# Finer-grained partner loads for the second tile, each shift group with its own semaphore

A Trainium2 kernel in raw Bass, reviewed for correctness before it was run.

## The reference

~~~python
import numpy as np
import jax
import jax.numpy as jnp
def _softmax(x, axis=-1):
    return jax.nn.softmax(x, axis=axis)
def _gelu(x):
    return jax.nn.gelu(x, approximate=True)
def _silu(x):
    return jax.nn.silu(x)
def _sigmoid(x):
    return jax.nn.sigmoid(x)
def _layernorm(x, axis=-1, eps=1e-05):
    m = jnp.mean(x, axis=axis, keepdims=True)
    v = jnp.var(x, axis=axis, keepdims=True)
    return (x - m) / jnp.sqrt(v + eps)
def _scatter_add(tgt, idx, src, axis=0):
    return tgt.at[idx].add(src)
def _segment_sum(src, seg, n):
    return jax.ops.segment_sum(src, seg, n)
kernel_name = 'mk_dlrm_tower_d1_rec_r8_eb191a'
def setup_inputs(seed: int=0):
    np.random.seed(seed)
    _w = jnp.asarray
    def _rec_inputs():
        import jax
        import jax.numpy as jnp
        _tk = jax.random.key(seed)
        dense_ctx = jax.random.normal(jax.random.fold_in(_tk, 190), (1024, 16), jnp.float32)
        ids = jnp.stack([jax.random.randint(jax.random.fold_in(_tk, 200 + f), (1024,), 0, v, jnp.int32) for f, v in enumerate([12500, 12500, 125000, 12500, 1000, 1250, 1250, 12500, 1250, 12500, 125000, 125000, 12500, 1000, 125000, 125000, 125000, 1000, 125000, 1250, 1250, 12500, 1000, 1000, 1000, 1000, 12500, 125000, 1250, 125000, 1000, 1250, 1000, 12500, 12500, 12500, 1250, 1250, 125000])], axis=1)
        tbl_0 = 0.05 * jax.random.normal(jax.random.fold_in(_tk, 500 + 0), (12500, 16), jnp.float32)
        tbl_1 = 0.05 * jax.random.normal(jax.random.fold_in(_tk, 500 + 1), (12500, 16), jnp.float32)
        tbl_2 = 0.05 * jax.random.normal(jax.random.fold_in(_tk, 500 + 2), (125000, 16), jnp.float32)
        tbl_3 = 0.05 * jax.random.normal(jax.random.fold_in(_tk, 500 + 3), (12500, 16), jnp.float32)
        tbl_4 = 0.05 * jax.random.normal(jax.random.fold_in(_tk, 500 + 4), (1000, 16), jnp.float32)
        tbl_5 = 0.05 * jax.random.normal(jax.random.fold_in(_tk, 500 + 5), (1250, 16), jnp.float32)
        tbl_6 = 0.05 * jax.random.normal(jax.random.fold_in(_tk, 500 + 6), (1250, 16), jnp.float32)
        tbl_7 = 0.05 * jax.random.normal(jax.random.fold_in(_tk, 500 + 7), (12500, 16), jnp.float32)
        tbl_8 = 0.05 * jax.random.normal(jax.random.fold_in(_tk, 500 + 8), (1250, 16), jnp.float32)
        tbl_9 = 0.05 * jax.random.normal(jax.random.fold_in(_tk, 500 + 9), (12500, 16), jnp.float32)
        tbl_10 = 0.05 * jax.random.normal(jax.random.fold_in(_tk, 500 + 10), (125000, 16), jnp.float32)
        tbl_11 = 0.05 * jax.random.normal(jax.random.fold_in(_tk, 500 + 11), (125000, 16), jnp.float32)
        tbl_12 = 0.05 * jax.random.normal(jax.random.fold_in(_tk, 500 + 12), (12500, 16), jnp.float32)
        tbl_13 = 0.05 * jax.random.normal(jax.random.fold_in(_tk, 500 + 13), (1000, 16), jnp.float32)
        tbl_14 = 0.05 * jax.random.normal(jax.random.fold_in(_tk, 500 + 14), (125000, 16), jnp.float32)
        tbl_15 = 0.05 * jax.random.normal(jax.random.fold_in(_tk, 500 + 15), (125000, 16), jnp.float32)
        tbl_16 = 0.05 * jax.random.normal(jax.random.fold_in(_tk, 500 + 16), (125000, 16), jnp.float32)
        tbl_17 = 0.05 * jax.random.normal(jax.random.fold_in(_tk, 500 + 17), (1000, 16), jnp.float32)
        tbl_18 = 0.05 * jax.random.normal(jax.random.fold_in(_tk, 500 + 18), (125000, 16), jnp.float32)
        tbl_19 = 0.05 * jax.random.normal(jax.random.fold_in(_tk, 500 + 19), (1250, 16), jnp.float32)
        tbl_20 = 0.05 * jax.random.normal(jax.random.fold_in(_tk, 500 + 20), (1250, 16), jnp.float32)
        tbl_21 = 0.05 * jax.random.normal(jax.random.fold_in(_tk, 500 + 21), (12500, 16), jnp.float32)
        tbl_22 = 0.05 * jax.random.normal(jax.random.fold_in(_tk, 500 + 22), (1000, 16), jnp.float32)
        tbl_23 = 0.05 * jax.random.normal(jax.random.fold_in(_tk, 500 + 23), (1000, 16), jnp.float32)
        tbl_24 = 0.05 * jax.random.normal(jax.random.fold_in(_tk, 500 + 24), (1000, 16), jnp.float32)
        tbl_25 = 0.05 * jax.random.normal(jax.random.fold_in(_tk, 500 + 25), (1000, 16), jnp.float32)
        tbl_26 = 0.05 * jax.random.normal(jax.random.fold_in(_tk, 500 + 26), (12500, 16), jnp.float32)
        tbl_27 = 0.05 * jax.random.normal(jax.random.fold_in(_tk, 500 + 27), (125000, 16), jnp.float32)
        tbl_28 = 0.05 * jax.random.normal(jax.random.fold_in(_tk, 500 + 28), (1250, 16), jnp.float32)
        tbl_29 = 0.05 * jax.random.normal(jax.random.fold_in(_tk, 500 + 29), (125000, 16), jnp.float32)
        tbl_30 = 0.05 * jax.random.normal(jax.random.fold_in(_tk, 500 + 30), (1000, 16), jnp.float32)
        tbl_31 = 0.05 * jax.random.normal(jax.random.fold_in(_tk, 500 + 31), (1250, 16), jnp.float32)
        tbl_32 = 0.05 * jax.random.normal(jax.random.fold_in(_tk, 500 + 32), (1000, 16), jnp.float32)
        tbl_33 = 0.05 * jax.random.normal(jax.random.fold_in(_tk, 500 + 33), (12500, 16), jnp.float32)
        tbl_34 = 0.05 * jax.random.normal(jax.random.fold_in(_tk, 500 + 34), (12500, 16), jnp.float32)
        tbl_35 = 0.05 * jax.random.normal(jax.random.fold_in(_tk, 500 + 35), (12500, 16), jnp.float32)
        tbl_36 = 0.05 * jax.random.normal(jax.random.fold_in(_tk, 500 + 36), (1250, 16), jnp.float32)
        tbl_37 = 0.05 * jax.random.normal(jax.random.fold_in(_tk, 500 + 37), (1250, 16), jnp.float32)
        tbl_38 = 0.05 * jax.random.normal(jax.random.fold_in(_tk, 500 + 38), (125000, 16), jnp.float32)
        _rk = jax.random.fold_in(_tk, 7)
        W_top1 = 0.05 * jax.random.normal(jax.random.fold_in(_tk, 801), (400, 512), jnp.float32)
        W_top2 = 0.0441942 * jax.random.normal(jax.random.fold_in(_tk, 802), (512, 256), jnp.float32)
        W_top3 = 0.0625 * jax.random.normal(jax.random.fold_in(_tk, 803), (256, 1), jnp.float32)
        b_top1 = jnp.zeros((512,), jnp.float32)
        b_top2 = jnp.zeros((256,), jnp.float32)
        return (dense_ctx, ids, tbl_0, tbl_1, tbl_2, tbl_3, tbl_4, tbl_5, tbl_6, tbl_7, tbl_8, tbl_9, tbl_10, tbl_11, tbl_12, tbl_13, tbl_14, tbl_15, tbl_16, tbl_17, tbl_18, tbl_19, tbl_20, tbl_21, tbl_22, tbl_23, tbl_24, tbl_25, tbl_26, tbl_27, tbl_28, tbl_29, tbl_30, tbl_31, tbl_32, tbl_33, tbl_34, tbl_35, tbl_36, tbl_37, tbl_38, W_top1, b_top1, W_top2, b_top2, W_top3)
    dense_ctx, ids, tbl_0, tbl_1, tbl_2, tbl_3, tbl_4, tbl_5, tbl_6, tbl_7, tbl_8, tbl_9, tbl_10, tbl_11, tbl_12, tbl_13, tbl_14, tbl_15, tbl_16, tbl_17, tbl_18, tbl_19, tbl_20, tbl_21, tbl_22, tbl_23, tbl_24, tbl_25, tbl_26, tbl_27, tbl_28, tbl_29, tbl_30, tbl_31, tbl_32, tbl_33, tbl_34, tbl_35, tbl_36, tbl_37, tbl_38, W_top1, b_top1, W_top2, b_top2, W_top3 = _rec_inputs()
    def _L0_rec_setup():
        import jax, jax.numpy as jnp
        import numpy as np
        B, F0, D = (256, 39, 16)
        CROSS = [128, 128, 128]
        key = jax.random.key(seed)
        k0, k1, k2, k3 = jax.random.split(key, 4)
        inputs = jax.random.normal(k0, (B, F0, D), dtype=jnp.float32)
        f0 = jax.random.normal(k1, (F0 * F0, CROSS[0]), dtype=jnp.float32) * 0.05
        f1 = jax.random.normal(k2, (CROSS[0] * F0, CROSS[1]), dtype=jnp.float32) * 0.05
        f2 = jax.random.normal(k3, (CROSS[1] * F0, CROSS[2]), dtype=jnp.float32) * 0.05
        return {'inputs': inputs, 'f0': f0, 'f1': f1, 'f2': f2}
    _L0_rec_all = _L0_rec_setup()
    _L0_rec_in = {k: v for k, v in _L0_rec_all.items() if k in ('f0', 'f1', 'f2')}
    del _L0_rec_all
    return {'dense_ctx': dense_ctx, 'ids': ids, 'tbl_0': tbl_0, 'tbl_1': tbl_1, 'tbl_2': tbl_2, 'tbl_3': tbl_3, 'tbl_4': tbl_4, 'tbl_5': tbl_5, 'tbl_6': tbl_6, 'tbl_7': tbl_7, 'tbl_8': tbl_8, 'tbl_9': tbl_9, 'tbl_10': tbl_10, 'tbl_11': tbl_11, 'tbl_12': tbl_12, 'tbl_13': tbl_13, 'tbl_14': tbl_14, 'tbl_15': tbl_15, 'tbl_16': tbl_16, 'tbl_17': tbl_17, 'tbl_18': tbl_18, 'tbl_19': tbl_19, 'tbl_20': tbl_20, 'tbl_21': tbl_21, 'tbl_22': tbl_22, 'tbl_23': tbl_23, 'tbl_24': tbl_24, 'tbl_25': tbl_25, 'tbl_26': tbl_26, 'tbl_27': tbl_27, 'tbl_28': tbl_28, 'tbl_29': tbl_29, 'tbl_30': tbl_30, 'tbl_31': tbl_31, 'tbl_32': tbl_32, 'tbl_33': tbl_33, 'tbl_34': tbl_34, 'tbl_35': tbl_35, 'tbl_36': tbl_36, 'tbl_37': tbl_37, 'tbl_38': tbl_38, 'W_top1': W_top1, 'b_top1': b_top1, 'W_top2': W_top2, 'b_top2': b_top2, 'W_top3': W_top3, 'L0_rec_f0': _L0_rec_in['f0'], 'L0_rec_f1': _L0_rec_in['f1'], 'L0_rec_f2': _L0_rec_in['f2']}
def reference(dense_ctx, ids, tbl_0, tbl_1, tbl_2, tbl_3, tbl_4, tbl_5, tbl_6, tbl_7, tbl_8, tbl_9, tbl_10, tbl_11, tbl_12, tbl_13, tbl_14, tbl_15, tbl_16, tbl_17, tbl_18, tbl_19, tbl_20, tbl_21, tbl_22, tbl_23, tbl_24, tbl_25, tbl_26, tbl_27, tbl_28, tbl_29, tbl_30, tbl_31, tbl_32, tbl_33, tbl_34, tbl_35, tbl_36, tbl_37, tbl_38, W_top1, b_top1, W_top2, b_top2, W_top3, L0_rec_f0, L0_rec_f1, L0_rec_f2):
    import jax
    import jax.numpy as jnp
    def _L0_rec_ref(inputs, f0, f1, f2):
        import jax, jax.numpy as jnp
        import numpy as np
        B, F0, D = (256, 39, 16)
        CROSS = [128, 128, 128]
        filters = [f0, f1, f2]
        x0 = inputs
        xk = inputs
        outs = []
        for W in filters:
            b, f, d = x0.shape
            g = xk.shape[1]
            z = jnp.einsum('bfd,bgd->bfgd', x0, xk).reshape(b, f * g, d)
            cur = jnp.einsum('bpd,pm->bmd', z, W)
            outs.append(cur)
            xk = cur
        result = jnp.concatenate(outs, axis=1)
        return jnp.sum(result, axis=-1)
    e = jnp.stack([tbl_0[ids[:, 0]], tbl_1[ids[:, 1]], tbl_2[ids[:, 2]], tbl_3[ids[:, 3]], tbl_4[ids[:, 4]], tbl_5[ids[:, 5]], tbl_6[ids[:, 6]], tbl_7[ids[:, 7]], tbl_8[ids[:, 8]], tbl_9[ids[:, 9]], tbl_10[ids[:, 10]], tbl_11[ids[:, 11]], tbl_12[ids[:, 12]], tbl_13[ids[:, 13]], tbl_14[ids[:, 14]], tbl_15[ids[:, 15]], tbl_16[ids[:, 16]], tbl_17[ids[:, 17]], tbl_18[ids[:, 18]], tbl_19[ids[:, 19]], tbl_20[ids[:, 20]], tbl_21[ids[:, 21]], tbl_22[ids[:, 22]], tbl_23[ids[:, 23]], tbl_24[ids[:, 24]], tbl_25[ids[:, 25]], tbl_26[ids[:, 26]], tbl_27[ids[:, 27]], tbl_28[ids[:, 28]], tbl_29[ids[:, 29]], tbl_30[ids[:, 30]], tbl_31[ids[:, 31]], tbl_32[ids[:, 32]], tbl_33[ids[:, 33]], tbl_34[ids[:, 34]], tbl_35[ids[:, 35]], tbl_36[ids[:, 36]], tbl_37[ids[:, 37]], tbl_38[ids[:, 38]]], axis=1)
    z = _L0_rec_ref(e, L0_rec_f0, L0_rec_f1, L0_rec_f2)
    z = z.reshape(z.shape[0], -1)
    h = jnp.concatenate([z, dense_ctx], axis=1)
    h = jnp.maximum(h @ W_top1 + b_top1, 0.0)
    h = jnp.maximum(h @ W_top2 + b_top2, 0.0)
    y = h @ W_top3
    return y
_drawn_inputs = setup_inputs
def setup_inputs(seed=0):
    import zlib
    import numpy as np
    out = dict(_drawn_inputs(seed))
    spreads = {'b_top1': (0.0, 0.566), 'b_top2': (0.0, 0.1)}
    factors = {'tbl_0': 4.454,
     'tbl_1': 4.719,
     'tbl_2': 4.728,
     'tbl_3': 5.007,
     'tbl_4': 4.876,
     'tbl_5': 4.884,
     'tbl_6': 4.847,
     'tbl_7': 4.815,
     'tbl_8': 4.935,
     'tbl_9': 4.569,
     'tbl_10': 5.1,
     'tbl_11': 4.552,
     'tbl_12': 4.261,
     'tbl_13': 4.464,
     'tbl_14': 4.4,
     'tbl_15': 4.824,
     'tbl_16': 5.047,
     'tbl_17': 4.797,
     'tbl_18': 5.097,
     'tbl_19': 4.865,
     'tbl_20': 4.922,
     'tbl_21': 4.914,
     'tbl_22': 4.447,
     'tbl_23': 4.604,
     'tbl_24': 4.557,
     'tbl_25': 4.516,
     'tbl_26': 4.786,
     'tbl_27': 5.022,
     'tbl_28': 4.66,
     'tbl_29': 4.95,
     'tbl_30': 4.858,
     'tbl_31': 4.302,
     'tbl_32': 4.796,
     'tbl_33': 4.766,
     'tbl_34': 4.292,
     'tbl_35': 4.626,
     'tbl_36': 4.879,
     'tbl_37': 4.841,
     'tbl_38': 4.907,
     'L0_rec_f1': 5.15,
     'L0_rec_f2': 8.0}
    for name, (base, spread) in spreads.items():
        noise = np.random.default_rng([zlib.crc32(name.encode()), seed]).standard_normal(out[name].shape)
        drawn = base * np.exp(spread * noise) if base else spread * noise
        out[name] = jnp.asarray(drawn.astype(out[name].dtype))
    for name, factor in factors.items():
        out[name] = (out[name] * factor).astype(out[name].dtype)
    return out
~~~

## The kernel before

This version passed the check below.

Parts that the change does not touch are left out, as marked.

~~~python
import concourse.bass as bass
from concourse import mybir
from contextlib import ExitStack
FP32 = mybir.dt.float32
F32R = mybir.dt.float32r
I32 = mybir.dt.int32
ALU = mybir.AluOpType
ACT = mybir.ActivationFunctionType
AX = mybir.AxisListType
B, F, D, H = 1024, 39, 16, 128
N1, N2, ND = 512, 256, 16
P = 128
BLK_B = P // D
TILE_B = 4 * BLK_B
QUADS = B // P
TILES, BLOCKS = 4, 16
COLS = 4 * P
REP = 3
FX = F + 1
SPARE = P - REP * F
PAIRK = 7
FULL = PAIRK - 1
WHOLE_SHIFTS = REP * FULL
END_FIELDS, END_SHIFTS = 10, 4
END = END_FIELDS * END_SHIFTS
LAST_ROWS = REP * END
X_AT = 320
X_LOADS, END_LOADS, WIDE_STORES, DIAG_LOADS = REP + 1, REP, 2, BLK_B
PARTNER_LOADS, LATE_LOADS = REP + 1, REP + 1 + REP
PIECES = 10
A_PIECES = [0, 2, 4, 6, 8]
D_PIECES = [1, 3, 5, 7, 9]
D_OPS = sum(min(4, F - 4 * q) for q in D_PIECES)
PARTS = 4 * len(A_PIECES)
WARM_UP = 14
TREE = 3
BANKS = 4
class Steps:
    def __init__(self, begin, lag):
        self.pair = [begin + 4 * k for k in range(PAIRK)]
        self.high = [x + 1 for x in self.pair]
        self.low = [x + 2 for x in self.pair]
        self.sum = [x + lag for x in self.pair]
        self.x_bank = begin - 2
        self.x_end = self.pair[FULL - 1] + 2
        self.cur1 = self.sum[-1] + 1
LATE = PAIRK // 2
S_USUAL, S_BEGIN = Steps(3, 7), Steps(8, 5)
S_X = 17
G_LAG = 4
G_STEP = {10 * n + 42: (0, n) for n in range(2, BLOCKS - G_LAG)}
# ... lines 52 to 59 left out
S_Y = 159
Q_HALVE, Q_FINISH, Q_HIGH, Q_LOW = 7, 8, 9, 7
S_X_HIGH, S_X_LOW = 20, 28
LAST_HALVE, LAST_FINISH = [1, 7], [2, 8]
CURS = 3
FIELDS = 4
GATHERS = (F + FIELDS - 1) // FIELDS
WIDE = F + 20
def rows_of(k):
    return P if k < FULL else LAST_ROWS
def g_made(u, at):
    late = [s for s, (back, _) in G_STEP.items() if s < at and (back == 0 or u > 0)]
    return max(0, u * BLOCKS - G_LAG) + len(late)
def x_turned(u, at):
    return min(QUADS * TILES, u * TILES + 1 + len([i for i in range(TILES) if 4 * PIECES * i + S_X <= at]))
def cin_kernel(nc, t, out):
    ctx = ExitStack()
    with ctx:
        def sb(name, shape, dt=FP32):
            return ctx.enter_context(nc.sbuf_tensor(name, shape, dt))
        def bank(name):
            return ctx.enter_context(nc.psum_tensor(name, [P, 512], FP32))
        def sem(name):
            return ctx.enter_context(nc.semaphore(name))
        ident = sb("ident", [P, P])
        w0_hi = sb("w0_hi", [P, PAIRK, H], F32R)
        w0_lo = sb("w0_lo", [P, PAIRK, H], F32R)
        take_low = sb("take_low", [P, 2])
        w1_hi = sb("w1_hi", [P, F * H], F32R)
# ... lines 89 to 101 left out
        x_rep = [sb(f"x_rep{i}", [P, COLS]) for i in range(2)]
        x_stack = sb("x_stack", [REP * F, 2 * P])
        x_end = [sb(f"x_end{i}", [LAST_ROWS, COLS]) for i in range(2)]
        partners = [sb(f"partners{i}", [P, PAIRK, COLS]) for i in range(2)]
        pairs_hi = [sb(f"pairs_hi{i}", [P, COLS], F32R) for i in range(2)]
        pairs_lo = [sb(f"pairs_lo{i}", [P, COLS], F32R) for i in range(2)]
# ... lines 108 to 116 left out
        G = sb("G", [P, TILES, FX, TILE_B])
# ... lines 118 to 126 left out
        gx_bank = bank("gx_bank")
        x_turns = [gx_bank[:, X_AT:X_AT + REP * F], gx_bank[:, X_AT + REP * F:X_AT + 4 * F]]
        h_sums = [cur1_bank[:, m * P:(m + 1) * P] for m in range(N1 // P)]
        h1_last = [pieces[m][:, 0:P] for m in range(N1 // P)]
        h2_last = [pairs[:, 0:P], gx_bank[:, 0:P]]
        w0_raw = partners[1][:, 0:2, :].rearrange("p j c -> p (j c)")[:, 0:PAIRK * H].rearrange(
            "p (k m) -> p k m", m=H)
        w0_swapped = partners[1][:, 2:4, :].rearrange("p j c -> p (j c)")[:, 0:PAIRK * H].rearrange(
            "p (k m) -> p k m", m=H)
        w1_raw = [(parts[i][:, 0:n, :], slice(i * PARTS * H, (i * PARTS + n) * H))
                  for i, n in ((0, PARTS), (1, F - PARTS))]
        shift_rows = G[:].rearrange("p t f b -> p (t f b)")[:, 0:PAIRK * P].rearrange("p (k r) -> p k r", r=P)
        first_banks = pieces + [x_bank, pairs, gx_bank]
        first_pairs = partners[0]
        spare_rows = x_diag[1][:].rearrange("p n e b f -> p (n e b f)")
        first_hi = [pairs_hi[0][:], pairs_hi[1][:], cur1_hi[1][:], spare_rows[:, 0:COLS]]
        first_lo = [pairs_lo[0][:], pairs_lo[1][:], cur1_lo[1][:], spare_rows[:, COLS:2 * COLS]]
        x_wide = t["x_wide"]
        const_loaded = sem("const_loaded")
        w0_loaded = sem("w0_loaded")
        w1_loaded = [sem(f"w1_loaded{i}") for i in range(2)]
        top_loaded = sem("top_loaded")
        ids_loaded = sem("ids_loaded")
        first_row_loaded = sem("first_row_loaded")
        w0_summed = sem("w0_summed")
        w0_hi_ready = sem("w0_hi_ready")
        w0_lo_ready = sem("w0_lo_ready")
        w1_hi_ready = sem("w1_hi_ready")
        w1_lo_ready = sem("w1_lo_ready")
        gathered = [sem(f"gathered{i}") for i in range(2)]
        rows_ready = sem("rows_ready")
        ones_set = sem("ones_set")
        x_rep_loaded = [sem(f"x_rep_loaded{i}") for i in range(2)]
        x_stack_loaded = sem("x_stack_loaded")
        x_end_loaded = [sem(f"x_end_loaded{i}") for i in range(2)]
        transposed = sem("transposed")
        x_cols_ready = sem("x_cols_ready")
        x_bank_ready = sem("x_bank_ready")
        first_partners = sem("first_partners")
        rows_stored = sem("rows_stored")
        wide_stored = sem("wide_stored")
        partners_loaded = [sem(f"partners_loaded{i}") for i in range(2)]
        partners_late = [sem(f"partners_late{i}") for i in range(2)]
        pairs_ready = sem("pairs_ready")
        pairs_hi_ready = sem("pairs_hi_ready")
        pairs_lo_ready = sem("pairs_lo_ready")
        pairs_used = sem("pairs_used")
        cur1_hi_ready = sem("cur1_hi_ready")
        cur1_lo_ready = sem("cur1_lo_ready")
        sum1_ready = sem("sum1_ready")
        l2d_ready = sem("l2d_ready")
        l2a_ready = sem("l2a_ready")
        acc_done = sem("acc_done")
        prod_done = sem("prod_done")
        tree_done = sem("tree_done")
        halved = sem("halved")
        cur2_ready = sem("cur2_ready")
        cur2_hi_ready = sem("cur2_hi_ready")
        cur2_lo_ready = sem("cur2_lo_ready")
        x_hi_ready = sem("x_hi_ready")
        x_lo_ready = sem("x_lo_ready")
        diag_cleared = sem("diag_cleared")
        x_diag_loaded = [sem(f"x_diag_loaded{i}") for i in range(2)]
        g_ready = sem("g_ready")
        g_copied = sem("g_copied")
        l3_ready = sem("l3_ready")
        l3_copied = sem("l3_copied")
        h1_ready = sem("h1_ready")
        h1_copied = sem("h1_copied")
        h2_ready = sem("h2_ready")
        h2_copied = sem("h2_copied")
        last_added = sem("last_added")
        sum2_last = sem("sum2_last")
        h1_last_ready = sem("h1_last_ready")
        h1_last_act = sem("h1_last_act")
        h1_last_dve = sem("h1_last_dve")
        h2_last_ready = sem("h2_last_ready")
        h2_last_act = sem("h2_last_act")
        h2_last_dve = sem("h2_last_dve")
        y_ready = sem("y_ready")
        y_copied = sem("y_copied")
        out_stored = sem("out_stored")
        block = ctx.enter_context(nc.Block())
# ... lines 210 to 220 left out
        def _(sp):
# ... lines 222 to 238 left out
                sp.dma_start(some, src[TILE_B:P, 0, :]).then_inc(wide_stored, 16)
                more = bass.AP(flat.tensor, flat.offset + (F + FIELDS) * COLS, [[D, P], [FIELDS * COLS, 4], [1, D]])
                sp.dma_start(more, src[:, 1:5, :]).then_inc(wide_stored, 16)
            def load_x(tile, i):
                wait(sp, pairs_ready, (tile - 1) * PAIRK)
                wait(sp, x_cols_ready, tile - 1)
                sp.wait_ge(rows_stored, (tile + 1) * 16)
                first = x_wide[bass.ds(tile, 1), 0:F, :].rearrange("o r c -> (o r) c")
                for r in range(REP):
                    sp.dma_start(x_rep[i % 2][r * F:(r + 1) * F, :], first).then_inc(x_rep_loaded[i % 2], 16)
                sp.dma_start(x_rep[i % 2][REP * F:P, :], first[0:SPARE, :]).then_inc(x_rep_loaded[i % 2], 16)
            def load_stack(tile):
                wait(sp, transposed, tile)
                first = x_wide[bass.ds(tile, 1), 0:F, :].rearrange("o r c -> (o r) c")
                for r in range(REP):
                    sp.dma_start(x_stack[r * F:(r + 1) * F, 0:P], first[:, r * P:(r + 1) * P]
                                 ).then_inc(x_stack_loaded, 16)
                sp.dma_start(x_stack[0:F, P:2 * P], first[:, REP * P:4 * P]).then_inc(x_stack_loaded, 16)
            def load_end(tile, i):
                first = x_wide[bass.ds(tile, 1), 0:F, :].rearrange("o r c -> (o r) c")
                end = first[SPARE:SPARE + 1, :]
                src = bass.AP(end.tensor, end.offset, [[0, END_SHIFTS], [COLS, END_FIELDS], [1, COLS]])
                for r in range(REP):
                    sp.dma_start(x_end[i % 2][r * END:(r + 1) * END, :], src).then_inc(x_end_loaded[i % 2], 16)
            def load_partners(tile, i, a, b, loaded):
                if tile == 2 and a == 0:
                    sp.wait_ge(pairs_lo_ready, PAIRK)
                sp.wait_ge(wide_stored, (tile + 1) * WIDE_STORES * 16)
                flat = x_wide[bass.ds(tile, 1), :, :]
                for r in range(REP):
                    src = bass.AP(flat.tensor, flat.offset + (r + a * REP) * COLS,
                                  [[COLS, F], [REP * COLS, b - a], [1, COLS]])
                    sp.dma_start(partners[i % 2][r * F:(r + 1) * F, a:b, :], src).then_inc(loaded[i % 2], 16)
                src = bass.AP(flat.tensor, flat.offset + (WHOLE_SHIFTS + a) * COLS,
                              [[COLS, SPARE], [COLS, b - a], [1, COLS]])
                sp.dma_start(partners[i % 2][REP * F:P, a:b, :], src).then_inc(loaded[i % 2], 16)
            def load_late(tile, i):
                load_end(tile, i)
                load_partners(tile, i, LATE, FULL, partners_late)
                flat = x_wide[bass.ds(tile, 1), :, :]
                src = bass.AP(flat.tensor, flat.offset + (SPARE + WHOLE_SHIFTS) * COLS,
                              [[COLS, END_SHIFTS], [COLS, END_FIELDS], [1, COLS]])
                for r in range(REP):
                    sp.dma_start(partners[i % 2][r * END:(r + 1) * END, FULL, :], src
                                 ).then_inc(partners_late[i % 2], 16)
            def load_diag(tile, i, half):
                split, used = value(sp, tile + 1), value(sp, (tile - 1) * 4 + 2 * half + 2)
                sp.wait_ge(x_lo_ready, split)
                if isinstance(tile, int) and tile == 0:
                    sp.wait_ge(diag_cleared, half + 1)
                else:
                    sp.wait_ge(g_ready, used)
                for b in range(BLK_B):
                    at = slice(b * D, (b + 1) * D)
                    sp.dma_start(x_diag[half][at, :, :, b, :].bitcast(FP32), x_split[i % 2][at, 2 * half:2 * half + 2].bitcast(FP32)
                                 ).then_inc(x_diag_loaded[half], 16)
            store_tile(0, 0)
            load_x(0, 0)
            load_stack(0)
            load_end(0, 0)
            sp.wait_ge(wide_stored, WIDE_STORES * 16)
            store_tile(1, 1)
            load_x(1, 1)
            sp.wait_ge(w0_lo_ready, 1)
            sp.wait_ge(cur1_hi_ready, 1)
            load_partners(1, 1, 0, LATE, partners_loaded)
            load_late(1, 1)
            load_stack(1)
            def quad(u, first, last):
                for i in range(TILES):
                    tile, ahead = u * TILES + i, not (last and i >= TILES - 2)
                    if ahead:
                        store_tile(tile + 2, (i + 2) % TILES)
                    load_diag(tile, i, 0)
                    if ahead:
                        load_x(tile + 2, (i + 2) % TILES)
                        load_partners(tile + 2, (i + 2) % TILES, 0, LATE, partners_loaded)
                        load_late(tile + 2, (i + 2) % TILES)
                    if ahead:
                        load_stack(tile + 2)
                    load_diag(tile, i, 1)
                    if first and i == 0:
                        load_top()
            def load_top():
                sp.dma_start(w2[:], t["w2"].rearrange("(f g) m -> g f m", g=H)).then_inc(top_loaded, 16)
                sp.dma_start(wt1[:], t["wt1"].rearrange("(k p) n -> p k n", p=P)).then_inc(top_loaded, 16)
                sp.dma_start(wt2[:], t["wt2"].rearrange("(k p) n -> p k n", p=P)).then_inc(top_loaded, 16)
                sp.dma_start(wt3[:], t["wt3"]).then_inc(top_loaded, 16)
                sp.dma_start(bt1[:], t["bt1"]).then_inc(top_loaded, 16)
                sp.dma_start(bt2[:], t["bt2"]).then_inc(top_loaded, 16)
                sp.dma_start(dense[:], t["dense"]).then_inc(top_loaded, 16)
            over_quads(sp, quad)
            sp.wait_ge(y_copied, QUADS)
            sp.dma_start(out, y).then_inc(out_stored, 16)
            sp.wait_ge(out_stored, 16)
        @block.gpsimd
        def _(pool):
            def find_rows(tile, i):
                wait(pool, gathered[i % 2], value(pool, (tile - i % 2) * GATHERS * 8))
                wait(pool, rows_stored, (tile - 1) * 16)
                wait(pool, wide_stored, (tile - 1) * WIDE_STORES * 16)
                pool.tensor_tensor(rows[i % 2][:], ids[:, bass.ds(tile, 1), :].rearrange("p o j -> p (o j)"),
                                   first_row[:], ALU.add).then_inc(rows_ready, 1)
                pool.wait_ge(rows_ready, value(pool, tile + 1))
            def gather(tile, i, j):
                pool.indirect_dma_start(
                    emb[i % 2][:, j, :], None, t["table"],
                    bass.IndirectOffsetOnAxis(ap=rows[i % 2][:, j:j + 1], axis=0)).then_inc(gathered[i % 2], 16)
# ... lines 347 to 376 left out
            def quad(u, first, last):
                for n in range(BLOCKS):
                    i, k = n // 4, n % 4
                    tile = u * TILES + i + 3
                    if first and i == 0:
                        add_parts(u, n)
                        if k == 1:
                            pool.memset(x_diag[1][:].bitcast(FP32), 0.0).then_inc(diag_cleared, 1)
                    if not (last and i >= 1):
                        for j in range(GATHERS * k // 4, GATHERS * (k + 1) // 4):
                            gather(tile, i + 3, j)
                    if k == 3 and not last:
                        find_rows(tile + 1, i + 4)
                    if last and n == BLOCKS - 1:
                        add_last_parts()
                    elif not (first and i == 0):
                        add_parts(u, n)
            over_quads(pool, quad)
        @block.scalar
        def _(act):
# ... lines 397 to 424 left out
            def copy_x_rep(tile, i):
                act.wait_ge(x_rep_loaded[i % 2], (tile - i % 2) * 8 * X_LOADS + 16 * X_LOADS)
                act.wait_ge(pairs_ready, tile * PAIRK)
                nc.scalar.activation(x_bank[:], x_rep[i % 2][:], ACT.Copy).then_inc(x_bank_ready, 1)
            def copy_x_end(tile, i):
                act.wait_ge(x_end_loaded[i % 2], (tile - i % 2) * 8 * END_LOADS + 16 * END_LOADS)
                act.wait_ge(pairs_ready, tile * PAIRK + FULL)
                nc.scalar.activation(x_bank[0:LAST_ROWS, :], x_end[i % 2][:], ACT.Copy).then_inc(x_bank_ready, 1)
            def take_first_high(k):
                rows = rows_of(k)
                act.wait_ge(pairs_ready, k + 1)
                wait(act, pairs_used, k - len(first_hi) + 1)
                nc.scalar.activation(first_hi[k % len(first_hi)][0:rows, :], first_pairs[0:rows, k, :], ACT.Copy
                                     ).then_inc(pairs_hi_ready, 1)
            def take_pairs_high(tile, i, k):
                g, buf, rows = tile * PAIRK + k, (i * PAIRK + k) % 2, rows_of(k)
                act.wait_ge(pairs_ready, g + 1)
                wait(act, pairs_used, g - 1)
                nc.scalar.activation(pairs_hi[buf][0:rows, :], pairs[0:rows, :], ACT.Copy).then_inc(pairs_hi_ready, 1)
            def copy_cur1_hi(tile, i):
                act.wait_ge(pairs_used, (tile + 1) * PAIRK)
                wait(act, l2d_ready, (tile - 1) * 4 * len(D_PIECES))
                nc.scalar.activation(cur1_hi[i % 2][:], cur1_bank[:], ACT.Copy).then_inc(cur1_hi_ready, 1)
# ... lines 448 to 478 left out
            act.wait_ge(w0_summed, 1)
            nc.scalar.activation(w0_hi[:, 0:FULL, :], w0_raw[:, 0:FULL, :], ACT.Copy)
            nc.scalar.activation(w0_lo[:, FULL, :], w0_raw[:, FULL, :], ACT.Copy).then_inc(w0_hi_ready, 1)
            for (part, cols), loaded in zip(w1_raw, w1_loaded):
                act.wait_ge(loaded, 16)
                nc.scalar.activation(w1_hi[:, cols], part.rearrange("p f m -> p (f m)"), ACT.Copy
                                     ).then_inc(w1_hi_ready, 1)
            act.wait_ge(ones_set, TILES)
            for k in range(PAIRK):
                take_first_high(k)
                if k == 0:
# ... lines 490 to 493 left out
            def quad(u, first, last):
                for i in range(TILES):
                    tile, more = u * TILES + i, not (last and i == TILES - 1)
                    for s in range(4 * PIECES):
                        n, q = 4 * i + s // PIECES, s % PIECES
                        if q in A_PIECES:
                            weigh_piece(u, n, q)
                        at = 4 * PIECES * i + s
                        steps = S_BEGIN if first and i == 0 else S_USUAL
                        if more and s == steps.x_bank:
                            copy_x_rep(tile + 1, i + 1)
                        if more and s == steps.x_end:
                            copy_x_end(tile + 1, i + 1)
                        if more and s in steps.high:
                            take_pairs_high(tile + 1, i + 1, steps.high.index(s))
                        if more and s == S_X + 1:
                            copy_x_cols(tile + 1, (i + 1) % TILES)
                        if more and s == S_X_HIGH:
                            take_x_high(tile + 1, (i + 1) % TILES)
                        if q == Q_HIGH:
# ... lines 514 to 521 left out
                        if not first:
# ... lines 523 to 528 left out
                            if at == S_Y:
                                copy_y(u - 1)
                        if more and s == steps.cur1:
                            copy_cur1_hi(tile + 1, i + 1)
            over_quads(act, quad)
            u = QUADS - 1
            copy_g(u, BLOCKS - 4)
            copy_g(u, BLOCKS - 3)
            for n in range(BLOCKS - 2, BLOCKS):
                take_cur2_high(u, n)
                copy_g(u, n)
            act.wait_ge(g_copied, QUADS * BLOCKS)
            act.wait_ge(y_ready, u)
            nc.scalar.activation(sum2.rearrange("p (t b) -> p t b", b=TILE_B), G[:, :, F, :], ACT.Copy
                                 ).then_inc(sum2_last, 1)
            act.wait_ge(l3_ready, u + 1)
            nc.scalar.activation(sum3, cur1_bank[:, 0:P], ACT.Copy).then_inc(l3_copied, 1)
            for m in (0, 2):
                act.wait_ge(h1_last_ready, m + 1)
                nc.scalar.activation(h1[:, m, :], h1_last[m], ACT.Relu, bias=bt1[:, m:m + 1]).then_inc(h1_last_act, 1)
            act.wait_ge(h2_last_ready, 1)
            act.wait_ge(h1_last_ready, N1 // P)
            nc.scalar.activation(h2[:, 0, :], h2_last[0], ACT.Relu, bias=bt2[:, 0:1]).then_inc(h2_last_act, 1)
            copy_y(u)
        @block.vector
        def _(dve):
            def sum_piece(u, n, q):
                g, i = u * BLOCKS + n, D_PIECES.index(q)
                if i == 0:
                    dve.wait_ge(prod_done, g * len(A_PIECES) + 1)
                dve.wait_ge(l2d_ready, g * len(D_PIECES) + i + 1)
                src = pieces[(n * PIECES + q) % BANKS]
                for r in range(min(4, F - 4 * q)):
                    f, e = 4 * q + r, 4 * i + r
                    acc = parts[n % 2][:, r, :]
                    if i > 0 and r % 2 == 0:
                        dve.wait_ge(acc_done, g * D_OPS + min(e - 2, D_OPS))
                    nc.vector.scalar_tensor_tensor(acc, src[:, r * H:(r + 1) * H], x_cols[n // 4][:, n % 4, f:f + 1],
                                                   acc, ALU.mult, ALU.add).then_inc(acc_done, 1)
            def make_pairs(tile, i, k):
                g, rows = tile * PAIRK + k, rows_of(k)
                if k in (0, FULL):
                    dve.wait_ge(x_bank_ready, 2 * tile - (1 if k == 0 else 0))
                if k == 0:
                    dve.wait_ge(partners_loaded[i % 2], (tile + i % 2) * 8 * PARTNER_LOADS)
                if k == LATE:
                    dve.wait_ge(partners_late[i % 2], (tile + i % 2) * 8 * LATE_LOADS)
                dve.wait_ge(pairs_lo_ready, g)
                nc.vector.tensor_tensor(pairs[0:rows, :], partners[i % 2][0:rows, k, :], x_bank[0:rows, :],
                                        ALU.mult).then_inc(pairs_ready, 1)
            def make_first_pairs(k):
                rows = rows_of(k)
                dve.wait_ge(x_rep_loaded[0], 16 * X_LOADS)
                dve.wait_ge(first_partners, k + 1)
                if k == FULL:
                    dve.wait_ge(x_end_loaded[0], 16 * END_LOADS)
                x = x_rep[0] if k < FULL else x_end[0]
                nc.vector.tensor_tensor(first_pairs[0:rows, k, :], first_banks[k][0:rows, :], x[0:rows, :],
                                        ALU.mult).then_inc(pairs_ready, 1)
            def take_low_of(hi, lo, src, k):
                rows = rows_of(k)
                if k < FULL:
                    nc.vector.tensor_tensor(lo[0:rows, :], src, hi[0:rows, :].bitcast(FP32), ALU.subtract
                                            ).then_inc(pairs_lo_ready, 1)
                else:
                    nc.vector.scalar_tensor_tensor(lo[0:rows, :], hi[0:rows, :].bitcast(FP32),
                                                   take_low[0:rows, 0:1], src, ALU.mult, ALU.add
                                                   ).then_inc(pairs_lo_ready, 1)
            def take_first_low(k):
                dve.wait_ge(pairs_hi_ready, k + 1)
                wait(dve, pairs_used, k - len(first_lo) + 1)
                take_low_of(first_hi[k % len(first_hi)], first_lo[k % len(first_lo)], first_pairs[0:rows_of(k), k, :], k)
            def take_pairs_low(tile, i, k):
                g, buf = tile * PAIRK + k, (i * PAIRK + k) % 2
                dve.wait_ge(pairs_hi_ready, g + 1)
                wait(dve, pairs_used, g - 1)
                take_low_of(pairs_hi[buf], pairs_lo[buf], pairs[0:rows_of(k), :], k)
            def take_cur1(tile, col, i):
                dve.wait_ge(cur1_hi_ready, tile + 1)
                nc.vector.tensor_tensor(cur1_lo[i % 2][:], cur1_bank[:], cur1_hi[i % 2][:].bitcast(FP32),
                                        ALU.subtract).then_inc(cur1_lo_ready, 1)
                nc.vector.tensor_reduce(sum1[:, bass.ds(col, TILE_B)],
                                        cur1_bank[:].rearrange("p (b d) -> p b d", d=D), AX.X, ALU.add
                                        ).then_inc(sum1_ready, 1)
            def add_last_parts():
                g, v, out4 = QUADS * BLOCKS - 1, parts[(BLOCKS - 1) % 2], tails[(BLOCKS - 1) % 2]
# ... lines 615 to 643 left out
            dve.wait_ge(w0_hi_ready, 1)
            nc.vector.tensor_tensor(w0_lo[:, 0:FULL, :], w0_raw[:, 0:FULL, :], w0_hi[:, 0:FULL, :].bitcast(FP32),
                                    ALU.subtract)
            nc.vector.scalar_tensor_tensor(w0_hi[:, FULL, :], w0_lo[:, FULL, :].bitcast(FP32), take_low[:, 1:2],
                                           w0_raw[:, FULL, :], ALU.mult, ALU.add).then_inc(w0_lo_ready, 1)
            for n, (part, cols) in enumerate(w1_raw):
                dve.wait_ge(w1_hi_ready, n + 1)
                nc.vector.tensor_tensor(w1_lo[:, cols], part.rearrange("p f m -> p (f m)"),
                                        w1_hi[:, cols].bitcast(FP32), ALU.subtract).then_inc(w1_lo_ready, 1)
            make_first_pairs(0)
            for k in range(1, PAIRK):
                make_first_pairs(k)
                take_first_low(k - 1)
            take_first_low(PAIRK - 1)
            take_cur1(0, 0, 0)
            take_x_low(0, 0)
            def quad(u, first, last):
                for i in range(TILES):
                    tile, more = u * TILES + i, not (last and i == TILES - 1)
                    for s in range(4 * PIECES):
                        n, q = 4 * i + s // PIECES, s % PIECES
                        if q in D_PIECES:
                            sum_piece(u, n, q)
                        if last and n == BLOCKS - 1:
                            if q in LAST_HALVE:
                                halve_tails(u, n - 2 + LAST_HALVE.index(q))
                            if q in LAST_FINISH:
                                finish_cur2(u, n - 2 + LAST_FINISH.index(q))
                        elif q in (Q_HALVE, Q_FINISH):
                            step = halve_tails if q == Q_HALVE else finish_cur2
                            if n >= 2:
                                step(u, n - 2)
                            elif not first:
                                step(u - 1, BLOCKS + n - 2)
                        steps = S_BEGIN if first and i == 0 else S_USUAL
                        if more and s in steps.pair:
                            make_pairs(tile + 1, i + 1, steps.pair.index(s))
                        if more and s in steps.low:
                            take_pairs_low(tile + 1, i + 1, steps.low.index(s))
                        if q == Q_LOW:
                            if n >= 3:
                                take_cur2_low(u, n - 3)
                            elif not first:
                                take_cur2_low(u - 1, BLOCKS + n - 3)
                        if more and s == S_X_LOW:
                            take_x_low(tile + 1, (i + 1) % TILES)
                        if more and s == steps.cur1 + 1:
                            take_cur1(tile + 1, (tile + 1) * TILE_B, i + 1)
            over_quads(dve, quad)
# ... lines 693 to 708 left out
        def _(pe):
            def transpose_x(tile, i, gs):
                pe.wait_ge(x_stack_loaded, (tile + 1) * (REP + 1) * 16)
                wait(pe, x_cols_ready, tile)
                wait(pe, g_copied, gs)
                nc.tensor.transpose(x_turns[0], x_stack[:, 0:P], ident[0:REP * F, 0:REP * F])
                nc.tensor.transpose(x_turns[1], x_stack[0:F, P:2 * P], ident[0:F, 0:F]).then_inc(transposed, 1)
            def shift_first(k):
# ... lines 717 to 722 left out
            def sum_pairs(tile, i, k):
                g, buf, rows = tile * PAIRK + k, (i * PAIRK + k) % 2, rows_of(k)
                pe.wait_ge(pairs_lo_ready, g + 1)
                if k == 0:
# ... lines 727 to 737 left out
                if tile == 0:
                    hi, lo = first_hi[k % len(first_hi)][0:rows, :], first_lo[k % len(first_lo)][0:rows, :]
                if k < FULL:
                    nc.tensor.matmul(cur1_bank[:], w0_hi[0:rows, k, :], hi, start=k == 0, stop=False)
                    nc.tensor.matmul(cur1_bank[:], w0_lo[0:rows, k, :], hi, start=False, stop=False)
                nc.tensor.matmul(cur1_bank[:], w0_hi[0:rows, k, :], lo, start=False, stop=k == PAIRK - 1
                                 ).then_inc(pairs_used, 1)
            def layer2_piece(u, n, q):
                width = min(4, F - 4 * q) * H
                dst = pieces[(n * PIECES + q) % BANKS]
                g, back = (u * BLOCKS + n, q - BANKS) if q >= BANKS else (u * BLOCKS + n - 1, q - BANKS + PIECES)
                if back in D_PIECES:
                    wait(pe, acc_done, g * D_OPS + min(4 * (D_PIECES.index(back) + 1), D_OPS))
                else:
                    wait(pe, prod_done, g * len(A_PIECES) + A_PIECES.index(back) + 1)
                lo, hi = cur1_lo[n // 4 % 2], cur1_hi[n // 4 % 2]
# ... lines 754 to 757 left out
                nc.tensor.matmul(dst[:, 0:width], lo[:, cols], w1_hi[:, ws], start=False, stop=True
                                 ).then_inc(l2d_ready if q in D_PIECES else l2a_ready, 1)
            def make_g(u, n, turned=QUADS * TILES):
                g = u * BLOCKS + n
# ... lines 762 to 818 left out
            pe.wait_ge(const_loaded, 3 * 16)
            for k in range(PAIRK):
                shift_first(k)
                if k == 1:
# ... lines 823 to 826 left out
                if k >= 3:
                    sum_pairs(0, 0, k - 3)
            for k in range(PAIRK - 3, PAIRK):
                sum_pairs(0, 0, k)
            pe.wait_ge(w1_hi_ready, 2)
            pe.wait_ge(w1_lo_ready, 2)
            warm_up(6, pieces[3])
            def quad(u, first, last):
                for i in range(TILES):
                    tile, more = u * TILES + i, not (last and i == TILES - 1)
                    pe.wait_ge(cur1_hi_ready, tile + 1)
                    pe.wait_ge(cur1_lo_ready, tile + 1)
                    for s in range(4 * PIECES):
                        n, q = 4 * i + s // PIECES, s % PIECES
                        at = 4 * PIECES * i + s
                        layer2_piece(u, n, q)
                        if more and s == S_X:
                            transpose_x(tile + 1, (i + 1) % TILES, g_made(u, at))
                        steps = S_BEGIN if first and i == 0 else S_USUAL
                        if more and s in steps.sum:
                            sum_pairs(tile + 1, i + 1, steps.sum.index(s))
                        if at in G_STEP:
# ... lines 849 to 900 left out
def kernel(**inputs):
# ... lines 902 to 905 left out
    w0 = np.asarray(inputs["L0_rec_f0"])
    one, two = np.full((PAIRK, P), -1), np.full((PAIRK, P), -1)
    for k in range(FULL):
        one[k] = np.arange(P) % F
        two[k] = one[k] + np.where(np.arange(P) < REP * F, REP * k + np.arange(P) // F, WHOLE_SHIFTS + k)
    end = np.arange(LAST_ROWS) % END
    one[FULL, 0:LAST_ROWS] = SPARE + end % END_FIELDS
    two[FULL, 0:LAST_ROWS] = SPARE + WHOLE_SHIFTS + end % END_FIELDS + end // END_FIELDS
    two %= F
    first, swapped, seen = np.zeros((PAIRK, P, H), w0.dtype), np.zeros((PAIRK, P, H), w0.dtype), {}
    for k in range(PAIRK):
        for r in range(rows_of(k)):
            a, b = one[k, r], two[k, r]
            if seen.setdefault((min(a, b), max(a, b)), (k, r % END if k == FULL else r)) == (
                    k, r % END if k == FULL else r):
                first[k, r] = w0[a * F + b]
                if a != b:
# ... lines 923 to 936 left out
    dense[0:ND] = np.asarray(inputs["dense_ctx"]).T
    shift_rows = np.zeros((P, PAIRK, P), np.float32)
    shift_rows[0:F] = i[:, None, None] == two
    def by_partition(v):
        return np.ascontiguousarray(np.asarray(v).reshape(-1, P).T)
    arrays = {
        "ids": np.ascontiguousarray(ids), "first_row": np.ascontiguousarray(first_row),
        "w0": first.reshape(PAIRK * P, H), "w0_swapped": swapped.reshape(PAIRK * P, H), "take_low": take_low,
        "w1": np.asarray(inputs["L0_rec_f1"]), "w2": np.asarray(inputs["L0_rec_f2"]),
        "wt1": wt1, "bt1": by_partition(inputs["b_top1"]),
# ... lines 947 to 953 left out
    t = {k: nc.dram_tensor(f"in_{k}", v.shape, mybir.dt.from_np(v.dtype), kind="ExternalInput").ap()
         for k, v in arrays.items()}
    t["x_wide"] = nc.dram_tensor("x_wide", (B // TILE_B, WIDE, COLS), FP32, kind="Internal").ap()
    out = nc.dram_tensor("out", (1, B), FP32, kind="ExternalOutput").ap()
# ... lines 958 to 961 left out
~~~

## The change

The partner rows of tile 1 used to arrive as two large batches, so the first pair product waited for half of them. The change loads one shift group at a time, each with its own semaphore, so that product k of tile 1 starts once group k has landed. Groups 3 to 5 are paced behind the early products, and the end rows and last group follow them. Later tiles keep the two-batch scheme, with wait counts rebased because tile 1 no longer feeds those semaphores.

~~~diff
--- before.py
+++ after.py
@@ -166,8 +166,10 @@
         rows_stored = sem("rows_stored")
         wide_stored = sem("wide_stored")
         partners_loaded = [sem(f"partners_loaded{i}") for i in range(2)]
         partners_late = [sem(f"partners_late{i}") for i in range(2)]
+        second_loaded = [sem(f"second_loaded{k}") for k in range(FULL)]
+        second_late = sem("second_late")
         pairs_ready = sem("pairs_ready")
         pairs_hi_ready = sem("pairs_hi_ready")
         pairs_lo_ready = sem("pairs_lo_ready")
         pairs_used = sem("pairs_used")
@@ -274,14 +276,19 @@
                 sp.dma_start(partners[i % 2][REP * F:P, a:b, :], src).then_inc(loaded[i % 2], 16)
             def load_late(tile, i):
                 load_end(tile, i)
                 load_partners(tile, i, LATE, FULL, partners_late)
+                load_last_group(tile, i)
+            def load_second_group(k):
+                wait(sp, pairs_ready, PAIRK + k - 2 if k > 2 else 0)
+                load_partners(1, 1, k, k + 1, second_loaded[k:k + 1] * 2)
+            def load_last_group(tile, i):
                 flat = x_wide[bass.ds(tile, 1), :, :]
                 src = bass.AP(flat.tensor, flat.offset + (SPARE + WHOLE_SHIFTS) * COLS,
                               [[COLS, END_SHIFTS], [COLS, END_FIELDS], [1, COLS]])
                 for r in range(REP):
                     sp.dma_start(partners[i % 2][r * END:(r + 1) * END, FULL, :], src
-                                 ).then_inc(partners_late[i % 2], 16)
+                                 ).then_inc(second_late if tile == 1 else partners_late[i % 2], 16)
             def load_diag(tile, i, half):
                 split, used = value(sp, tile + 1), value(sp, (tile - 1) * 4 + 2 * half + 2)
                 sp.wait_ge(x_lo_ready, split)
                 if isinstance(tile, int) and tile == 0:
@@ -300,11 +307,15 @@
             store_tile(1, 1)
             load_x(1, 1)
             sp.wait_ge(w0_lo_ready, 1)
             sp.wait_ge(cur1_hi_ready, 1)
-            load_partners(1, 1, 0, LATE, partners_loaded)
-            load_late(1, 1)
+            for k in range(LATE):
+                load_second_group(k)
             load_stack(1)
+            for k in range(LATE, FULL):
+                load_second_group(k)
+            load_end(1, 1)
+            load_last_group(1, 1)
             def quad(u, first, last):
                 for i in range(TILES):
                     tile, ahead = u * TILES + i, not (last and i >= TILES - 2)
                     if ahead:
@@ -568,12 +579,16 @@
             def make_pairs(tile, i, k):
                 g, rows = tile * PAIRK + k, rows_of(k)
                 if k in (0, FULL):
                     dve.wait_ge(x_bank_ready, 2 * tile - (1 if k == 0 else 0))
-                if k == 0:
-                    dve.wait_ge(partners_loaded[i % 2], (tile + i % 2) * 8 * PARTNER_LOADS)
-                if k == LATE:
-                    dve.wait_ge(partners_late[i % 2], (tile + i % 2) * 8 * LATE_LOADS)
+                if tile == 1 and k < FULL:
+                    dve.wait_ge(second_loaded[k], 16 * PARTNER_LOADS)
+                if tile == 1 and k == FULL:
+                    dve.wait_ge(second_late, 16 * REP)
+                if tile > 1 and k == 0:
+                    dve.wait_ge(partners_loaded[i % 2], (tile - i % 2) * 8 * PARTNER_LOADS)
+                if tile > 1 and k == LATE:
+                    dve.wait_ge(partners_late[i % 2], (tile - i % 2) * 8 * LATE_LOADS)
                 dve.wait_ge(pairs_lo_ready, g)
                 nc.vector.tensor_tensor(pairs[0:rows, :], partners[i % 2][0:rows, k, :], x_bank[0:rows, :],
                                         ALU.mult).then_inc(pairs_ready, 1)
             def make_first_pairs(k):
~~~

## The check

The check is the build for the chip, then a run in the instruction-level simulator with its race detector on. The run must end, and the outputs must be finite and agree with the reference within bounds. The ways it can end:

A. it passes
B. a data race: two accesses to the same memory (SBUF, PSUM or DRAM) that nothing orders, a PSUM bank conflict among them
C. a semaphore race: a wait that different increments can meet, or an increment or clear that is not ordered with a wait and can change what the wait sees
D. deadlock or hang: instructions wait on each other for ever, whether the build finds the cycle, the simulator stops, or the run times out
E. NaN or inf turns up in an output or on the way
F. wrong values: finite, but they differ from the reference by more than the check allows
G. a read of memory that was never written or still holds another tile's data, or an access out of bounds
H. the build refuses the kernel: no space, an operand or instruction that the hardware rules do not allow, or a check of the builder such as low-precision accumulation
I. the chip stops the program with an error

## The review, before the run

**Counts for tile 1.** `load_second_group(k)` passes `second_loaded[k:k + 1] * 2`, so `loaded[i % 2]` is `second_loaded[k]` for either parity. `load_partners` issues REP + 1 = 4 DMAs, giving 64. `make_pairs` waits `16 * PARTNER_LOADS` = 64, the full total. `load_last_group(1, 1)` issues 3 DMAs on `second_late`, giving 48, and the wait is `16 * REP` = 48. No partial count is used.

**Counts for later tiles.**
- `partners_loaded[0]`: tile 2 waits 2·8·4 = 64 and tile 4 waits 128, for one and two loads.
- `partners_loaded[1]`: tile 3 now waits (3−1)·32 = 64, and tile 3 is its first load. Tile 5 waits 128.
- `partners_late`: seven DMAs per tile make 112. Tiles 2 and 3 wait 112; tiles 4 and 5 wait 224. The three last-group DMAs still count here, so group FULL needs no extra wait.

**Addresses.** With a=k, b=k+1 the source offset is `(r + a * REP) * COLS` and the middle dimension has count 1. The spare rows start at `WHOLE_SHIFTS + a`. These are the slices the batched form wrote to slot k.

**Overwriting `partners[1]`.** `w0_raw` and `w0_swapped` lie in slots 0 to 3. SP still waits `w0_lo_ready` and `cur1_hi_ready` before any group, and the remaining groups only move later. Tile 3 reuses the buffer after `load_x(3)` waits `pairs_ready` 14. By then DVE has waited on all six `second_loaded` and on `second_late`, so both the reads and the earlier DMA writes are ordered.

**Deadlock, the main new risk.** SP now blocks on `pairs_ready` 8, 9 and 10 before groups 3, 4 and 5. Those are products 0, 1 and 2 of tile 1, at steps 8, 12 and 16 of the first quad.
- Product 0 needs `second_loaded[0]`, already issued, and `x_bank_ready` 1. That comes from `copy_x_rep` at step 6, fed by the earlier `load_x(1, 1)`.
- Products 1 and 2 need groups 1 and 2, issued without pacing.
- Product 3 at step 20 needs group 3, released at step 8. Groups 4 and 5 are likewise released ahead of steps 24 and 28.
- `copy_x_end` at step 30 needs `load_end(1, 1)`, now after group 5 but released by step 16.
- PE transposes tile 1 at step 17 and needs `x_stack_loaded` 128. `load_stack(1)` sits before the first pacing wait.
- `store_tile(2, 2)` and `load_diag(0, 0, 0)` are delayed to step 16. `find_rows(4)` on Pool wants `rows_stored` 48 only at block 3. The G steps shown begin at 62, since `G_STEP` starts with 10·2+42; the entries in the left-out lines follow cur2, which is finished two blocks late. No cycle found.

**Other reuse.** `x_stack` is reloaded behind `wait(sp, transposed, tile)`. `x_end[1]` is next written for tile 3 after `pairs_ready` 14, which follows its copy into `x_bank`.

**Builder matters.** Seven more semaphores bring the visible total to about 78, against the 256 on the core, of which some are reserved. `load_last_group` is defined after `load_late` but resolved at the call.

**Least trusted place.** `if tile > 1 and k == 0` would be evaluated on a register expression if the middle quads are a runtime loop. The passing version already runs `max(0, u * BLOCKS - G_LAG)` and `u > 0` in `g_made`, so greater-than must work there and count as true. `tile == 1` behaves like the existing `if tile == 0` in `sum_pairs`, which must be false for later quads or the old kernel would use the wrong buffers. Tile 1 belongs to the first quad and the prologue, where the tile number should be a plain integer.

**Numerics.** Same products in the same order; no new uninitialised read.

Chances: A 91%, B 2%, C 1%, D 2%, E 0.5%, F 1%, G 0.5%, H 1.5%, I 0.5%.

Forecast: A

## The result

The version passed the check.

## An earlier try

An earlier version of this change failed with a semaphore race:

~~~text
SemaphoreRace: DVE (I-9396) waits for semaphore $131 second_loaded >= 64, which can be met by SP (I-90) (incremented it to 16), SP (I-91) (incremented it to 32), SP (I-92) (incremented it to 48), SP (I-93) (incremented it to 64) and also by SP (I-100) (incremented it to 144), SP (I-101) (incremented it to 160), SP (I-102) (incremented it to 176), SP (I-103) (incremented it to 192): on hardware the wait may pass after either.
~~~

From that version to this one:

~~~diff
--- before.py
+++ after.py
@@ -161,19 +161,19 @@
         x_end_loaded = [sem(f"x_end_loaded{i}") for i in range(2)]
         transposed = sem("transposed")
         x_cols_ready = sem("x_cols_ready")
         x_bank_ready = sem("x_bank_ready")
         first_partners = sem("first_partners")
         rows_stored = sem("rows_stored")
         wide_stored = sem("wide_stored")
         partners_loaded = [sem(f"partners_loaded{i}") for i in range(2)]
         partners_late = [sem(f"partners_late{i}") for i in range(2)]
-        second_loaded = [None, sem("second_loaded")]
+        second_loaded = [sem(f"second_loaded{k}") for k in range(FULL)]
         second_late = sem("second_late")
         pairs_ready = sem("pairs_ready")
         pairs_hi_ready = sem("pairs_hi_ready")
         pairs_lo_ready = sem("pairs_lo_ready")
         pairs_used = sem("pairs_used")
         cur1_hi_ready = sem("cur1_hi_ready")
         cur1_lo_ready = sem("cur1_lo_ready")
         sum1_ready = sem("sum1_ready")
         l2d_ready = sem("l2d_ready")
@@ -274,19 +274,19 @@
                 src = bass.AP(flat.tensor, flat.offset + (WHOLE_SHIFTS + a) * COLS,
                               [[COLS, SPARE], [COLS, b - a], [1, COLS]])
                 sp.dma_start(partners[i % 2][REP * F:P, a:b, :], src).then_inc(loaded[i % 2], 16)
             def load_late(tile, i):
                 load_end(tile, i)
                 load_partners(tile, i, LATE, FULL, partners_late)
                 load_last_group(tile, i)
             def load_second_group(k):
                 wait(sp, pairs_ready, PAIRK + k - 2 if k > 2 else 0)
-                load_partners(1, 1, k, k + 1, second_loaded)
+                load_partners(1, 1, k, k + 1, second_loaded[k:k + 1] * 2)
             def load_last_group(tile, i):
                 flat = x_wide[bass.ds(tile, 1), :, :]
                 src = bass.AP(flat.tensor, flat.offset + (SPARE + WHOLE_SHIFTS) * COLS,
                               [[COLS, END_SHIFTS], [COLS, END_FIELDS], [1, COLS]])
                 for r in range(REP):
                     sp.dma_start(partners[i % 2][r * END:(r + 1) * END, FULL, :], src
                                  ).then_inc(second_late if tile == 1 else partners_late[i % 2], 16)
             def load_diag(tile, i, half):
                 split, used = value(sp, tile + 1), value(sp, (tile - 1) * 4 + 2 * half + 2)
@@ -575,19 +575,19 @@
                     if i > 0 and r % 2 == 0:
                         dve.wait_ge(acc_done, g * D_OPS + min(e - 2, D_OPS))
                     nc.vector.scalar_tensor_tensor(acc, src[:, r * H:(r + 1) * H], x_cols[n // 4][:, n % 4, f:f + 1],
                                                    acc, ALU.mult, ALU.add).then_inc(acc_done, 1)
             def make_pairs(tile, i, k):
                 g, rows = tile * PAIRK + k, rows_of(k)
                 if k in (0, FULL):
                     dve.wait_ge(x_bank_ready, 2 * tile - (1 if k == 0 else 0))
                 if tile == 1 and k < FULL:
-                    dve.wait_ge(second_loaded[1], (k + 1) * 16 * PARTNER_LOADS)
+                    dve.wait_ge(second_loaded[k], 16 * PARTNER_LOADS)
                 if tile == 1 and k == FULL:
                     dve.wait_ge(second_late, 16 * REP)
                 if tile > 1 and k == 0:
                     dve.wait_ge(partners_loaded[i % 2], (tile - i % 2) * 8 * PARTNER_LOADS)
                 if tile > 1 and k == LATE:
                     dve.wait_ge(partners_late[i % 2], (tile - i % 2) * 8 * LATE_LOADS)
                 dve.wait_ge(pairs_lo_ready, g)
                 nc.vector.tensor_tensor(pairs[0:rows, :], partners[i % 2][0:rows, k, :], x_bank[0:rows, :],
                                         ALU.mult).then_inc(pairs_ready, 1)
~~~

## Which parts matter

Each of these was run through the same check:

- the change without its part at lines 283 to 283 (from `).then_inc(partners_late[i % 2], 16)`) of the kernel before: deadlocked ("DeadlockException: Deadlock detected! / simulate(): machine quiescent with 25 timeline(s) still parked — deadlock: /   core 0 I-16238: parked on DeviceAcquire { device: Engine { engine: PE, component: WAIT_STAGE }, role: OTHER, parts: DeviceParts { mask: 65535, mode: 0 } }")
- the change without its part at lines 572 to 575 (from `if k == 0:`) of the kernel before: deadlocked ("DeadlockException: Deadlock detected! / simulate(): machine quiescent with 14 timeline(s) still parked — deadlock: /   core 0 I-110: parked on SemWait { wait: SyncWait { sync_type: semaphore, id: 138, ant_name: Some("pairs_ready"), wait_mode: sem_ge_imm, wait_value: Some(8), wait_reg: None }, receive_overhead_ns: 0 }")

## Why

**One semaphore per group.** Groups 0, 1 and 2 of tile 1 are issued with no wait on each other's arrival: the pacing value in `PAIRK + k - 2 if k > 2 else 0` is 0 for them. Twelve DMAs can be in flight together. The earlier try put groups 0 to 5 on one semaphore and waited `(k + 1) * 16 * PARTNER_LOADS`. The detector refused it because `second_loaded >= 64` could be met by I-90 to I-93, which bring it to 64, and also by I-100 to I-103, which bring it to 144 through 192. In issue order the counts 144 to 192 are the third group's. Product 0 could therefore have read slot 0 of `partners[1]` on the strength of another group's arrivals.

In this version `second_loaded[k:k + 1] * 2` gives each group its own semaphore. Four DMAs add 64, and `dve.wait_ge(second_loaded[k], 16 * PARTNER_LOADS)` asks for all 64. Nothing else increments it. The only changes from the earlier try are this declaration, this argument and this wait, so they decide that outcome.

The `* 2` matters because `load_partners` indexes `loaded[i % 2]` with i = 1. A one-element list would have no entry 1 (not run).

**The last group.** `load_last_group(1, 1)` puts 3 × 16 = 48 on `second_late`, and the wait is `16 * REP` = 48. With the increment left on `partners_late`, the kernel deadlocked. That fits the code: DVE's product FULL of tile 1 waits for a semaphore that nothing raises. The message names a parked PE instruction, not that wait.

**The waits in `make_pairs`.** With the old waits, product 0 of tile 1 asks for `partners_loaded[1]` >= (1 + 1)·8·4 = 64, but tile 1 no longer raises that semaphore. In SP's code, `load_second_group(3)` with its wait for `pairs_ready` 8 comes before the quad that issues tile 3's loads. DVE stands at product 0, which is the eighth increment of `pairs_ready`, and SP stands before the loads that could free it. The run without this part deadlocked with an instruction parked on `pairs_ready` at value 8. ACT's `take_pairs_high` also waits for 8 there, so the message alone does not say which engine I-110 is.

**Later tiles.** The rebased `(tile - i % 2) * 8` gives tile 3 a wait of 64 on `partners_loaded[1]` and 112 on `partners_late[1]`, which is one tile's worth of each. Keeping `tile + i % 2` would have asked for 128 at tile 3. The second 64 comes from tile 5, behind `load_x(5)` waiting for `pairs_ready` 28, which is tile 3's own last product. That would be a cycle (not run).

**The pacing.** SP's waits for 8, 9 and 10 are met by products 0, 1 and 2 of tile 1. Those need groups 0 to 2 and `load_x(1, 1)`, all issued earlier in SP's code. `load_stack(1)` stands ahead of the first pacing wait, so PE's transpose at step 17 does not depend on it. Pacing a group on its own product would have closed a cycle (not run).

**Buffer reuse.** The groups overwrite `w0_raw` and `w0_swapped` only after `sp.wait_ge(w0_lo_ready, 1)`. Tile 3 overwrites `partners[1]` only after `pairs_ready` 14, which follows all seven products of tile 1.

**Not settled.** No run removes the pacing waits or the rebased counts alone. How `tile > 1` and `tile == 1` evaluate in the middle quads depends on `over_quads`, whose lines are left out. The pass shows only that the result works.

## On a chip

A pass shows the order and the values, not that the finer loads save time: the Trainium skill, "DMA: Bandwidth & Descriptors", gives each DMA a roughly fixed cost of about 2 µs, and tile 1's partner rows now take more, smaller DMAs. Whether product 0 starts earlier on a chip rests on nothing shown.

## The review in hindsight

The forecast was right. The deciding step was "`second_loaded[k]` for either parity", followed by 4 DMAs, 64 counts and "the full total": exactly the property whose absence made the earlier try a semaphore race. The rebased counts for tiles 2 to 5 and the ordering of SP's pacing waits carried the deadlock argument, apart from the step named below. The part-removed runs confirm that the new increment and the new waits depend on each other.

One weak spot is real. The review said that the `G_STEP` entries in the left-out lines "follow cur2, which is finished two blocks late", to argue that delaying `load_diag(0, 0, 0)` is harmless. The two-block lag can be read in DVE's `step(u, n - 2)`, but those entries are not printed, so that they follow cur2 was an inference stated as a fact. The review could also have said why groups 0 to 2 need a semaphore each, namely that they can be in flight together, instead of only counting to the full total.

## What to carry to other kernels

When a batched load is split into pieces that are in flight together, give each piece its own semaphore and wait for its full count; growing thresholds on one shared semaphore can be met by a later piece, as the earlier try showed. The Trainium skill, "DMA: Bandwidth & Descriptors", asks for one semaphore per in-flight slot for the same reason. When one trip's increments move to a new semaphore, move its waits with them and recount the later trips' waits on the old one: the run with the last group's increment left behind and the run with the waits left behind both deadlocked, while no run leaves out the recount alone.
